# A change to a kernel

A Trainium2 kernel in Tile for eight cores. Each change is traced through the code before it is run; then its result is given, and at the end why.

## The inputs

From the reference program:

~~~python
kernel_name = 'mk_macaron_d1_jaxref_r8_d34b66'
~~~

The reference program's inputs, by name, type and shape, before any split over the cores:

~~~text
L0_attn_hidden_states: bfloat16 [1, 2048, 512]
L0_attn_Wq: bfloat16 [4096, 512]
L0_attn_Wk: bfloat16 [1024, 512]
L0_attn_Wv: bfloat16 [1024, 512]
L0_attn_Wo: bfloat16 [512, 4096]
L0_attn_Wg: bfloat16 [4096, 512]
L0_attn_Win: bfloat16 [32, 512]
L0_attn_dt_bias: bfloat16 [32]
L0_attn_A_log_bias: bfloat16 [32]
L0_attn_gnorm_w: bfloat16 [128]
L0_ffn_router_weight: bfloat16 [64, 512]
L0_ffn_router_bias: bfloat16 [64]
L0_ffn_expert_bias: bfloat16 [64, 512]
~~~

## The kernel

This version passes the check below. Lines that stand in the diff are not repeated here, as marked.

~~~python
import numpy as np
import ml_dtypes
import concourse.bass as bass
import concourse.tile as tile
from concourse import mybir
BF = mybir.dt.bfloat16
F32 = mybir.dt.float32
ACT = mybir.ActivationFunctionType
ALU = mybir.AluOpType
PSUM = bass.MemoryType.PSUM
DRAM = bass.MemoryType.DRAM
GROUPS = [list(range(8))]
CORES = ("core_a", "core_b", "hbm")
P = 128
HID = 512
L = 2048
NCH = 16
NH = 4
def input_shard_spec():
    return {
        "L0_attn_Wq": (CORES, None),
        "L0_attn_Wk": (CORES, None),
        "L0_attn_Wv": (CORES, None),
        "L0_attn_Wg": (CORES, None),
        "L0_attn_Win": (CORES, None),
        "L0_attn_dt_bias": (CORES,),
        "L0_attn_A_log_bias": (CORES,),
        "L0_attn_Wo": (None, CORES),
    }
def _tables():
    inv = 1.0 / 10000.0 ** (np.arange(0, P, 2, dtype=np.float32) / P)
    ang = np.arange(L, dtype=np.float32)[None, :] * inv.astype(np.float32)[:, None]
    cos = np.concatenate([np.cos(ang), np.cos(ang)], 0)
    sin = np.concatenate([-np.sin(ang), np.sin(ang)], 0)
    idx = np.arange(P)
    b16 = lambda a: np.ascontiguousarray(a.astype(ml_dtypes.bfloat16))
    sel = np.zeros((P, 8, P), np.float32)
    for n in range(8):
        for s in range(8):
            for t in range(16):
                sel[s * 16 + t, n, n * 16 + t] = 1.0
    return dict(
        cs=b16(np.stack([cos, sin], 1)),
        ident=b16(np.eye(P)),
        ident32=np.eye(P, dtype=np.float32),
        ones=b16(np.full((P, P), 1.0 / P)),
# ... lines 47 to 53 stand in the diff
    nc = tc.nc
    out = outs[0]
    x_d = ins["L0_attn_hidden_states"]
    with ExitStack() as es:
        const = es.enter_context(tc.tile_pool(name="const", bufs=1))
        big = es.enter_context(tc.tile_pool(name="big", bufs=1))
        work = es.enter_context(tc.tile_pool(name="work", bufs=2))
        small = es.enter_context(tc.tile_pool(name="small", bufs=4))
        psum = es.enter_context(tc.tile_pool(name="psum", bufs=1, space=PSUM))
# ... lines 63 to 68 stand in the diff
        xb = []
        for a in range(2):
            t = big.tile([P, HID], BF, name=f"xb{a}")
            nc.sync.dma_start(
                out=t[:],
                in_=xv[bass.ds(pid, 1), a].rearrange("o n t h -> (o n) t h"),
# ... lines 75 to 97 stand in the diff
            t = big.tile([P, nt, HID], BF, name="raw_" + key, tag=tag, bufs=4 if tag == "gate" else 1)
            nc.sync.dma_start(
# ... lines 100 to 217 stand in the diff
                nc.vector.tensor_copy(
                    every[a][:, kt].rearrange("p n (r t) -> p n r t", r=8),
# ... lines 220 to 260 stand in the diff
        bcol = big.tile([P, NCH, NH], F32, name="bcol")
# ... lines 262 to 274 stand in the diff
                        nc.tensor.matmul(
                            p[:, j, 0:132],
                            ev[:, kt, n, :],
                            wvT[:, kt, :],
                            start=kt == 0,
                            stop=kt == 3,
                        )
                c0 = half * 8 + n2 * 2
                nc.scalar.copy(vtok[:, c0 : c0 + 2, :], p[:, :, 0:P])
                nc.vector.tensor_tensor(
                    zt[:, n2 * 2 : n2 * 2 + 2, :],
                    p[:, :, P : P + NH],
# ... lines 287 to 294 stand in the diff
            )
            nc.scalar.activation(na[:], na[:], ACT.Exp)
            nc.scalar.activation(na[:], na[:], ACT.Ln, bias=1.0)
            dt = s32("dt")
            nc.vector.scalar_tensor_tensor(
                dt[:], zt[:], 0.0, na[:], op0=ALU.max, op1=ALU.add
            )
            g = s32("g")
# ... lines 303 to 370 stand in the diff
            nc.scalar.copy(raw[:], p[:])
            nc.sync.dma_start(out=sw[0:64], in_=raw[64:128])
            nc.sync.dma_start(out=sw[64:128], in_=raw[0:64])
            return g, h, raw, sw
        def rope(unit):
            g, h, raw, sw = unit
            gs = slice(g * 512, (g + 1) * 512)
            nc.vector.tensor_tensor(raw[:], raw[:], cs_t[:, 0, gs], op=ALU.mult)
            nc.vector.tensor_tensor(sw[:], sw[:], cs_t[:, 1, gs], op=ALU.mult)
            nc.vector.tensor_tensor(qT[g][:, h, :], raw[:], sw[:], op=ALU.add)
        def k_transpose(g):
            p = pst("proj", 2, (P, 4, P), BF)
            for j in range(4):
# ... lines 384 to 417 stand in the diff
                wcol[:, c, :].unsqueeze(2).broadcast_to([P, NH, P]),
                op=ALU.mult,
            )
# ... lines 421 to 431 stand in the diff
        def t_scores(c):
            if c >= NCH:
                return
            cs = sl(c % 4)
            qt = qT[c // 4]
            ps = pst("s", 1, (P, NH, P))
            nc.tensor.matmul(ps[:], qt[:, NH, cs], qt[:, 0:NH, cs], start=True, stop=True)
            state["s", c] = ps
        def v_sd(c):
            if c >= NCH:
                return
            sd = work.tile([P, NH, P], BF, name="sd", tag="sd")
            nc.vector.tensor_tensor(sd[:], state.pop(("s", c))[:], dec[c][:], op=ALU.mult)
            state["sd", c] = sd
        def t_y(c):
            py = pst("y", 2, (P, NH, P))
            nc.tensor.matmul(
                py[:], vtok[:, c, :], state.pop(("sd", c))[:], start=True, stop=c == 0
            )
            if c > 0:
                sb = state["S"]
                for h in range(NH):
                    nc.tensor.matmul(
                        py[:, h, :], sb[:, h, :], qe[c][:, h, :], start=False, stop=h == NH - 1
                    )
            state["py", c] = py
        def t_cs(c):
            if c >= NCH - 1:
                return
            pc = pst("c", 1, (P, NH, P))
            nc.tensor.matmul(pc[:], ktok[:, c, :], vw[c][:], start=True, stop=True)
            state["pc"] = pc
        def v_S(c):
            if c >= NCH - 1:
                return
            pc = state.pop("pc")
            sb = work.tile([P, NH, P], BF, name="sb", tag="sb")
            if c == 0:
                nc.vector.tensor_copy(sb[:], pc[:])
            else:
                for h in range(NH):
                    nc.vector.scalar_tensor_tensor(
                        sb[:, h, :],
                        state["S"][:, h, :],
                        cdec[:, c, h : h + 1],
                        pc[:, h, :],
                        op0=ALU.mult,
                        op1=ALU.add,
                    )
            state["S"] = sb
        def a_sq(c):
            sq = work.tile([P, NH, P], BF, name="sq", tag="sq")
            nc.scalar.activation(sq[:], state["py", c][:], ACT.Square)
            state["sq", c] = sq
        def v_yg(c):
            yg = work.tile([P, NH, P], BF, name="yg", tag="yg")
            nc.vector.tensor_tensor(
                yg[:], state.pop(("py", c))[:], gate[c // 4][:, :, sl(c % 4)], op=ALU.mult
            )
            state["yg", c] = yg
        def t_ss(c):
            pss = pst("ss", 1, (P, NH, P))
            nc.tensor.matmul(
                pss[:], ones[:], state.pop(("sq", c))[:], start=True, stop=True
            )
            state["ss", c] = pss
        def a_rr(c):
            lt = work.tile([P, NH, P], F32, name="lt", tag="lt", bufs=1)
            nc.scalar.activation(lt[:], state.pop(("ss", c))[:], ACT.Ln, bias=eps[:])
            rr = work.tile([P, NH, P], BF, name="rr", tag="rr")
            nc.scalar.activation(rr[:], lt[:], ACT.Exp, scale=-0.5)
            state["rr", c] = rr
        def v_yn(c):
            if c < 0:
                return
            yg = state["yg", c]
            nc.vector.tensor_tensor(yg[:], yg[:], state.pop(("rr", c))[:], op=ALU.mult)
        def t_o(c):
            if c < 0:
                return
            yg = state.pop(("yg", c))
            po = pst("o", 1)
            for h in range(NH):
                nc.tensor.matmul(
                    po[:], yg[:, h, :], woT[:, h, :], start=h == 0, stop=h == NH - 1
                )
            state["po", c] = po
        def a_ob(c):
            if c < 0:
                return
# ... lines 522 to 640 stand in the diff
~~~

## The check

Each version is built for the chip and then run in the instruction-level simulator with its race detector on. The run must end, and the outputs must be finite and agree with the reference within bounds. A version can fail by a data race, a semaphore race, a deadlock, NaN or inf, wrong values, a read of memory that it has not written, or a refusal by the build. The simulator fills memory that was never written with NaN and refuses most reads of bytes that still belong to an earlier tile. Tile gives a tile its slot at its first write; tiles of one tag take their slots in the order in which the code first writes them, while other ready work may be reordered; a deadlock over slots is found when the kernel is built.

## Change 1, to the kernel above

~~~diff
--- before.py
+++ after.py
@@ -47,7 +47,8 @@
         sel=b16(sel),
         tri=(idx[:, None] <= idx[None, :]).astype(np.float32),
         one32=np.ones((P, P), np.float32),
-        mask=np.where(idx[None, :] >= idx[:, None], 0.0, -1e30).astype(np.float32),
+        maskb=b16(np.tile(np.where(idx[None, :] >= idx[:, None], 0.0, -1e30), (1, NH))),
+        hind=b16(np.tile(np.repeat(np.eye(NH), P, 1), (3, 8))),
     )
 def kernel(tc: tile.TileContext, ins: dict, outs: list) -> None:
     from contextlib import ExitStack
@@ -63,6 +64,10 @@
         dram = es.enter_context(tc.tile_pool(name="dram", bufs=1, space=DRAM))
         def pst(tag, bufs, shape=(P, 512), dt=F32):
             return psum.tile(list(shape), dt, name="ps_" + tag, tag=tag, bufs=bufs)
+        ET = mybir.EngineType
+        es.enter_context(
+            tc.manual_schedule(engines={ET.Activation, ET.PE, ET.DVE, ET.Pool})
+        )
         nc.scalar.preload_act_table_set("natural_log_exp_and_others")
         pid = nc.sync.partition_id()
         xv = x_d.rearrange("o (a n r t) h -> (o r) a n t h", a=2, n=8, r=8, t=16)
@@ -75,23 +80,16 @@
             )
             xb.append(t)
         tab = _tables()
-        def load_const(name, dt):
+        def load_const(name, dt, q):
             arr = tab[name]
             d = nc.inline_tensor(arr, name=f"c_{name}")
             t = const.tile(list(arr.shape), dt, name=name)
-            nc.gpsimd.dma_start(out=t[:], in_=d[:])
+            q.dma_start(out=t[:], in_=d[:])
             return t
-        ident = load_const("ident", BF)
-        rw = const.tile([64, HID], BF, name="rw")
-        nc.sync.dma_start(out=rw[:], in_=ins["L0_ffn_router_weight"][:, :])
-        eb = const.tile([64, HID], BF, name="eb")
-        nc.sync.dma_start(out=eb[:], in_=ins["L0_ffn_expert_bias"][:, :])
-        rb = const.tile([1, 64], BF, name="rb")
-        nc.sync.dma_start(out=rb[:], in_=ins["L0_ffn_router_bias"][:].unsqueeze(0))
-        onesrow = const.tile([1, P], BF, name="onesrow")
-        nc.vector.memset(onesrow[:], 1.0)
-        eps = const.tile([P, 1], F32, name="eps")
-        nc.vector.memset(eps[:], 1e-5)
+        def load_in(name, shape, src, q=nc.sync):
+            t = const.tile(shape, BF, name=name)
+            q.dma_start(out=t[:], in_=src)
+            return t
         def load_w(key, rows):
             nt = rows // P
             tag = {"Wq": "ktok", "Wg": "vtok", "Wo": "gate"}.get(key, "raw_" + key)
@@ -100,118 +98,204 @@
                 out=t[:], in_=ins["L0_attn_" + key].rearrange("(a p) h -> p a h", p=P)
             )
             return t
-        win = const.tile([NH, HID], BF, name="raw_Win")
-        nc.sync.dma_start(out=win[:], in_=ins["L0_attn_Win"][:, :])
+        ident = load_const("ident", BF, nc.gpsimd)
+        rw = load_in("rw", [64, HID], ins["L0_ffn_router_weight"][:, :])
+        rb = load_in("rb", [1, 64], ins["L0_ffn_router_bias"][:].unsqueeze(0))
+        eb = load_in("eb", [64, HID], ins["L0_ffn_expert_bias"][:, :])
         wv = load_w("Wv", 128)
+        win = load_in("raw_Win", [NH, HID], ins["L0_attn_Win"][:, :])
         wk = load_w("Wk", 128)
+        wq = load_w("Wq", 512)
         wg = load_w("Wg", 512)
-        wq = load_w("Wq", 512)
+        gw = load_in("gw", [P, 1], ins["L0_attn_gnorm_w"][:].unsqueeze(1))
+        alog = load_in("alog", [P, NH], ins["L0_attn_A_log_bias"][:].partition_broadcast(P))
+        dtb = load_in("dtb", [P, NH], ins["L0_attn_dt_bias"][:].partition_broadcast(P))
         wo = load_w("Wo", 512)
-        dtb = const.tile([P, NH], BF, name="dtb")
-        nc.sync.dma_start(out=dtb[:], in_=ins["L0_attn_dt_bias"][:].partition_broadcast(P))
-        alog = const.tile([P, NH], BF, name="alog")
-        nc.sync.dma_start(
-            out=alog[:], in_=ins["L0_attn_A_log_bias"][:].partition_broadcast(P)
-        )
-        gw = const.tile([P, 1], BF, name="gw")
-        nc.sync.dma_start(out=gw[:], in_=ins["L0_attn_gnorm_w"][:].unsqueeze(1))
-        tri = load_const("tri", F32)
-        one32 = load_const("one32", F32)
-        ident32 = load_const("ident32", F32)
-        mask = load_const("mask", F32)
-        ones = load_const("ones", BF)
-        cs_t = load_const("cs", BF)
-        sel = load_const("sel", BF)
+        tri = load_const("tri", F32, nc.gpsimd)
+        one32 = load_const("one32", F32, nc.gpsimd)
+        ident32 = load_const("ident32", F32, nc.gpsimd)
+        ones = load_const("ones", BF, nc.gpsimd)
+        maskb = load_const("maskb", BF, nc.gpsimd)
+        cs_t = load_const("cs", BF, nc.sync)
+        mov, stat = [], []
+        hind = nc.inline_tensor(tab["hind"], name="c_hind")
+        for a in range(2):
+            mt = big.tile([15, 8 * 512], BF, name=f"mov{a}")
+            nc.sync.dma_start(out=mt[3:15], in_=hind[:])
+            mov.append(mt)
+            stat.append(big.tile([15, 8, P], BF, name=f"stat{a}"))
+        sel = load_const("sel", BF, nc.sync)
+        onesrow = const.tile([1, P], BF, name="onesrow")
+        nc.vector.memset(onesrow[:], 1.0)
+        eps = const.tile([P, 1], F32, name="eps")
+        nc.vector.memset(eps[:], 1e-5)
+        for a in range(2):
+            nc.vector.memset(stat[a][:], 1.0)
+        sl = lambda i: slice(i * P, (i + 1) * P)
+        rot = [0]
+        def alt(shape=(P, 512), dt=F32):
+            tags = [("y", 2), ("s", 1), ("c", 1), ("ss", 1), ("y", 2), ("o", 1)]
+            t = tags[rot[0] % 6]
+            rot[0] += 1
+            return pst(t[0], t[1], shape, dt)
         rwT = const.tile([P, 4, 64], BF, name="rwT")
-        pt = pst("proj", 2, (P, 4, 64), BF)
+        pt = alt((P, 4, 64), BF)
         for kt in range(4):
-            nc.tensor.transpose(pt[:, kt, :], rw[:, kt * P : (kt + 1) * P], ident[:64, :64])
-        nc.vector.tensor_copy(rwT[:], pt[:])
-        def ln_stats(src, nm):
+            nc.tensor.transpose(pt[:, kt, :], rw[:, sl(kt)], ident[:64, :64])
+        nc.scalar.copy(rwT[:], pt[:])
+        def ln_stats(src, nm, n=P):
             st = small.tile([P, 6], F32, name="st", tag="st")
-            nc.vector.bn_stats(st[:], src)
+            nc.vector.bn_stats(st[:n], src)
             mv = small.tile([P, 2], F32, name="mv", tag="mv")
-            nc.vector.bn_aggr(mv[:], st[:])
+            nc.vector.bn_aggr(mv[:n], st[:n])
             rs = small.tile([P, 1], F32, name="rs", tag="rs")
-            nc.scalar.activation(rs[:], mv[:, 1:2], ACT.Ln, bias=eps[:])
-            nc.scalar.activation(rs[:], rs[:], ACT.Exp, scale=-0.5)
+            nc.scalar.activation(rs[:n], mv[:n, 1:2], ACT.Ln, bias=eps[:n])
+            nc.scalar.activation(rs[:n], rs[:n], ACT.Exp, scale=-0.5)
             return mv, rs
-        def normed_T(src, mv, rs, dst):
+        def normed_T(src, mv, rs, dst, n=P):
             h = work.tile([P, HID], BF, name="h", tag="h")
             nc.vector.tensor_scalar(
-                h[:], src, mv[:, 0:1], rs[:], op0=ALU.subtract, op1=ALU.mult
+                h[:n], src, mv[:n, 0:1], rs[:n], op0=ALU.subtract, op1=ALU.mult
             )
             p = pst("proj", 2, (P, 4, P), BF)
             for kt in range(4):
-                nc.tensor.transpose(p[:, kt, :], h[:, kt * P : (kt + 1) * P], ident[:])
-            nc.vector.tensor_copy(dst, p[:])
-        def ffn(src, dst):
-            for _ in ffn_steps(src, dst):
-                pass
-        def ffn_steps(src, dst):
-            mv, rs = ln_stats(src, "f")
+                nc.tensor.transpose(p[:, kt, :n], h[:n, sl(kt)], ident[:n, :n])
+            nc.vector.tensor_copy(dst, p[:, :, :n])
+        def ffn_steps(src, dst, n=P):
+            mv, rs = ln_stats(src, "f", n)
             yield
             hT = work.tile([P, 4, P], BF, name="hT", tag="hT")
-            normed_T(src, mv, rs, hT[:])
+            normed_T(src, mv, rs, hT[:, :, :n], n)
+            yield
             pl = pst("proj", 2, (P, 64))
             for kt in range(4):
-                nc.tensor.matmul(pl[:], hT[:, kt, :], rwT[:, kt, :], start=kt == 0, stop=False)
-            nc.tensor.matmul(pl[:], onesrow[:], rb[:], start=False, stop=True)
+                nc.tensor.matmul(
+                    pl[:n], hT[:, kt, :n], rwT[:, kt, :], start=kt == 0, stop=False
+                )
+            nc.tensor.matmul(pl[:n], onesrow[:, :n], rb[:], start=False, stop=True)
             m8 = small.tile([P, 8], F32, name="m8", tag="m8")
-            nc.vector.max(m8[:], pl[:])
+            nc.vector.max(m8[:n], pl[:n])
             nm = small.tile([P, 1], F32, name="nm", tag="nm")
-            nc.vector.tensor_scalar(nm[:], m8[:, 0:1], -1.0, None, op0=ALU.mult)
-            ex = small.tile([P, 64], F32, name="ex", tag="ex")
+            nc.vector.tensor_scalar(nm[:n], m8[:n, 0:1], -1.0, None, op0=ALU.mult)
+            ex = small.tile([P, 64], F32, name="ex", tag="ex", bufs=2)
             z = small.tile([P, 1], F32, name="z", tag="z")
-            nc.scalar.activation(ex[:], pl[:], ACT.Exp, bias=nm[:], accum_out=z[:])
+            nc.scalar.activation(ex[:n], pl[:n], ACT.Exp, bias=nm[:n], accum_out=z[:n])
             yield
             w = small.tile([P, 64], BF, name="w", tag="w")
             ws = small.tile([P, 1], F32, name="ws", tag="ws")
             nc.vector.scalar_tensor_tensor(
-                w[:], pl[:], m8[:, 7:8], ex[:], op0=ALU.is_ge, op1=ALU.mult, accum_out=ws[:]
-            )
+                w[:n], pl[:n], m8[:n, 7:8], ex[:n], op0=ALU.is_ge, op1=ALU.mult,
+                accum_out=ws[:n],
+            )
+            s2 = small.tile([P, 1], F32, name="s2", tag="s2")
+            nc.vector.tensor_scalar(z[:n], z[:n], 2.0, None, op0=ALU.mult)
+            nc.vector.reciprocal(s2[:n], z[:n])
             pw = pst("proj", 2, (64, P), BF)
-            nc.tensor.transpose(pw[:], w[:], ident[:])
+            nc.tensor.transpose(pw[:, :n], w[:n], ident[:n, :n])
             wT = small.tile([64, P], BF, name="wT", tag="wT")
-            nc.vector.tensor_copy(wT[:], pw[:])
-            pm = pst("proj", 2)
-            nc.tensor.matmul(pm[:], wT[:], eb[:], start=True, stop=True)
-            s2 = small.tile([P, 1], F32, name="s2", tag="s2")
-            nc.vector.tensor_scalar(z[:], z[:], 2.0, None, op0=ALU.mult)
-            nc.vector.reciprocal(s2[:], z[:])
+            nc.vector.tensor_copy(wT[:, :n], pw[:, :n])
             u = small.tile([P, 1], F32, name="u", tag="u")
             nc.vector.scalar_tensor_tensor(
-                u[:], ws[:], s2[:], rs[:], op0=ALU.mult, op1=ALU.mult
+                u[:n], ws[:n], s2[:n], rs[:n], op0=ALU.mult, op1=ALU.mult
             )
             c = small.tile([P, 1], F32, name="c", tag="c")
-            nc.vector.tensor_scalar(c[:], mv[:, 0:1], u[:], -1.0, op0=ALU.mult, op1=ALU.mult)
-            nc.vector.tensor_scalar(u[:], u[:], 1.0, None, op0=ALU.add)
+            nc.vector.tensor_scalar(
+                c[:n], mv[:n, 0:1], u[:n], -1.0, op0=ALU.mult, op1=ALU.mult
+            )
+            nc.vector.tensor_scalar(u[:n], u[:n], 1.0, None, op0=ALU.add)
             t = work.tile([P, HID], F32, name="t", tag="fft", bufs=1)
-            nc.vector.tensor_scalar(t[:], src, u[:], c[:], op0=ALU.mult, op1=ALU.add)
+            nc.vector.tensor_scalar(t[:n], src, u[:n], c[:n], op0=ALU.mult, op1=ALU.add)
+            yield
+            pm = pst("proj", 2)
+            nc.tensor.matmul(pm[:n], wT[:, :n], eb[:], start=True, stop=True)
             nc.vector.scalar_tensor_tensor(
-                dst, pm[:], s2[:], t[:], op0=ALU.mult, op1=ALU.add
+                dst, pm[:n], s2[:n], t[:n], op0=ALU.mult, op1=ALU.add
             )
         def exchange(cc, k, dst, src, pattern, repeat):
             kw = dict(repeat=pattern) if repeat else dict(rearrange=pattern)
             inc = cc.remote_dma_broadcast_einops(dst, src, remote_sem=cc.sems[k], **kw)
             cc.wait_inc(cc.sems[k], inc, acquire=[dst])
-        x1 = []
-        every = []
         evs = [big.tile([P, 8, 4, P], BF, name=f"ev{a}", tag=f"ev{a}") for a in range(2)]
+        every = [big.tile([P, 4, 8, P], BF, name=f"hc{a}", tag=f"hc{a}") for a in range(2)]
+        x1 = [big.tile([P, HID], F32, name=f"x1_{a}") for a in range(2)]
+        x1c = big.tile([32, HID], F32, name="x1c")
         cc1 = es.enter_context(ExitStack())
         ccg = cc1.enter_context(
             tc.collective(replica_groups=GROUPS, shared_outs=[e[:] for e in evs], sems=2)
         )
-        for a in range(2):
-            t = big.tile([P, HID], F32, name=f"x1_{a}")
-            ffn(xb[a][:], t[:])
-            x1.append(t)
+        def pre(a):
+            t = x1[a]
+            yield from ffn_steps(xb[a][:], t[:])
             mv, rs = ln_stats(t[:], "n")
+            yield
             hn = work.tile([P, 4, P], BF, name="hn", tag="hn")
             normed_T(t[:], mv, rs, hn[:])
-            ev = evs[a]
-            exchange(ccg, a, ev[:], hn[:], "R p k f -> S p R k f", True)
-            every.append(big.tile([P, 4, 8, P], BF, name=f"hc{a}"))
+            exchange(ccg, a, evs[a][:], hn[:], "R p k f -> S p R k f", True)
+            yield
+        def wT4(dst, srcs, scale=None):
+            p = alt((P, 4, P), BF)
+            for i, s in enumerate(srcs):
+                nc.tensor.transpose(p[:, i, :], s, ident[:])
+            if scale is None:
+                nc.scalar.copy(dst, p[:])
+            else:
+                nc.scalar.activation(dst, p[:], ACT.Copy, scale=scale)
+        wvT = const.tile([P, 4, 132], BF, name="wvT")
+        wkT = const.tile([P, 4, P], BF, name="wkT")
+        wgT = const.tile([P, NH, 4, P], BF, name="wgT")
+        wqT = const.tile([P, NH, 4, P], BF, name="wqT")
+        woT = const.tile([P, NH, HID], BF, name="woT")
+        gw32 = const.tile([P, 1], F32, name="gw32")
+        nA = const.tile([P, NH], F32, name="nA")
+        def w_v():
+            wT4(wvT[:, :, 0:P], [wv[:, 0, sl(k)] for k in range(4)])
+            pw_ = alt((P, 4, NH), BF)
+            for kt in range(4):
+                nc.tensor.transpose(pw_[:, kt, :], win[:, sl(kt)], ident[:NH, :NH])
+            nc.scalar.copy(wvT[:, :, P : P + NH], pw_[:])
+        def w_k():
+            wT4(wkT[:], [wk[:, 0, sl(k)] for k in range(4)])
+        def w_g(h):
+            wT4(wgT[:, h], [wg[:, h, sl(k)] for k in range(4)])
+        def w_q(h):
+            wT4(wqT[:, h], [wq[:, h, sl(k)] for k in range(4)])
+        def w_o(h):
+            wT4(
+                woT[:, h, :].rearrange("p (a b) -> p a b", a=4),
+                [wo[:, k, sl(h)] for k in range(4)],
+                gw32[:],
+            )
+        A = pre(0)
+        next(A)
+        next(A)
+        next(A)
+        w_v()
+        w_k()
+        w_q(0)
+        next(A)
+        w_q(1)
+        w_q(2)
+        next(A)
+        B = pre(1)
+        w_q(3)
+        w_g(0)
+        next(A)
+        next(B)
+        w_g(1)
+        w_g(2)
+        next(B)
+        w_g(3)
+        nc.vector.tensor_copy(gw32[:], gw[:])
+        nc.scalar.activation(nA[:], alog[:], ACT.Exp)
+        nc.vector.tensor_scalar(nA[:], nA[:], -1.0, None, op0=ALU.mult)
+        next(B)
+        w_o(0)
+        w_o(1)
+        next(B)
+        w_o(2)
+        w_o(3)
+        list(B)
+        nc.sync.dma_start(out=x1c[:], in_=x1[1][96:128])
         cc1.close()
         def hcopy(a):
             for kt in range(4):
@@ -220,41 +304,6 @@
                     evs[a][:, :, kt, :].rearrange("p r (n t) -> p n r t", n=8),
                 )
         recv = [big.tile([P, 8, HID], BF, name=f"recv{a}") for a in range(2)]
-        def wT4(dst, srcs, scale=None):
-            p = pst("proj", 2, (P, 4, P), BF)
-            for i, s in enumerate(srcs):
-                nc.tensor.transpose(p[:, i, :], s, ident[:])
-            if scale is None:
-                nc.scalar.copy(dst, p[:])
-            else:
-                nc.vector.tensor_scalar(dst, p[:], scale, None, op0=ALU.mult)
-        sl = lambda i: slice(i * P, (i + 1) * P)
-        wvT = const.tile([P, 4, 132], BF, name="wvT")
-        wT4(wvT[:, :, 0:P], [wv[:, 0, sl(k)] for k in range(4)])
-        pw_ = pst("proj", 2, (P, 4, NH), BF)
-        for kt in range(4):
-            nc.tensor.transpose(pw_[:, kt, :], win[:, sl(kt)], ident[:NH, :NH])
-        nc.vector.tensor_copy(wvT[:, :, P : P + NH], pw_[:])
-        wkT = const.tile([P, 4, P], BF, name="wkT")
-        wT4(wkT[:], [wk[:, 0, sl(k)] for k in range(4)])
-        wgT = const.tile([P, NH, 4, P], BF, name="wgT")
-        wqT = const.tile([P, NH, 4, P], BF, name="wqT")
-        woT = const.tile([P, NH, HID], BF, name="woT")
-        for h in range(NH):
-            wT4(wgT[:, h], [wg[:, h, sl(k)] for k in range(4)])
-        for h in range(NH):
-            wT4(wqT[:, h], [wq[:, h, sl(k)] for k in range(4)])
-        gw32 = const.tile([P, 1], F32, name="gw32")
-        nc.vector.tensor_copy(gw32[:], gw[:])
-        for h in range(NH):
-            wT4(
-                woT[:, h, :].rearrange("p (a b) -> p a b", a=4),
-                [wo[:, k, sl(h)] for k in range(4)],
-                gw32[:],
-            )
-        nA = const.tile([P, NH], F32, name="nA")
-        nc.scalar.activation(nA[:], alog[:], ACT.Exp)
-        nc.vector.tensor_scalar(nA[:], nA[:], -1.0, None, op0=ALU.mult)
         gate, qT, qe, vw, dec = {}, {}, {}, {}, {}
         ktok = big.tile([P, NCH, P], BF, name="ktok", tag="ktok")
         vtok = big.tile([P, NCH, P], BF, name="vtok", tag="vtok")
@@ -262,13 +311,15 @@
         cdec = big.tile([P, NCH, NH], F32, name="cdec")
         wcol = big.tile([P, NCH, NH], F32, name="wcol")
         def grp(g, kt):
-            n0 = (g % 2) * 4
-            return every[g // 2][:, kt, n0 : n0 + 4, :]
+            n0 = (g % 2) * 64
+            return evs[g // 2][:, :, kt, n0 : n0 + 64].rearrange(
+                "p r (n t) -> p n r t", n=4
+            )
         def v_dt(half):
             ev = every[half]
             zt = small.tile([P, 8, NH], F32, name="zt", tag="zt", bufs=2)
             for n2 in range(4):
-                p = pst("proj", 2, (P, 2, 256))
+                p = alt((P, 2, 256))
                 for j in range(2):
                     n = n2 * 2 + j
                     for kt in range(4):
@@ -287,8 +338,8 @@
                     dtb[:].unsqueeze(1).broadcast_to([P, 2, NH]),
                     op=ALU.add,
                 )
-            yield
             s32 = lambda nm: small.tile([P, 8, NH], F32, name=nm, tag=nm, bufs=2)
+            yield
             na = s32("na")
             nc.vector.scalar_tensor_tensor(
                 na[:], zt[:], -1.0, zt[:], op0=ALU.mult, op1=ALU.min
@@ -303,68 +354,77 @@
             nc.vector.tensor_tensor(
                 g[:], dt[:], nA[:].unsqueeze(1).broadcast_to([P, 8, NH]), op=ALU.mult
             )
-            pg = pst("proj", 2, (P, 2, 32))
+            nc.vector.tensor_scalar(dt[:], dt[:], 1e-18, None, op0=ALU.max)
+            yield
+            pg = alt((P, 2, 32))
             gf = g[:].rearrange("p a b -> p (a b)")
             nc.tensor.matmul(pg[:, 0, :], tri[:], gf, start=True, stop=True)
             nc.tensor.matmul(pg[:, 1, :], one32[:], gf, start=True, stop=True)
-            G = s32("G")
-            Gf = G[:].rearrange("p a b -> p (a b)")
-            nc.vector.tensor_copy(Gf, pg[:, 0, :])
             hs = slice(half * 8, half * 8 + 8)
+            nc.scalar.activation(dt[:], dt[:], ACT.Ln)
             nc.scalar.activation(
                 cdec[:, hs, :].rearrange("p a b -> p (a b)"), pg[:, 1, :], ACT.Exp
             )
-            nc.vector.tensor_scalar(dt[:], dt[:], 1e-18, None, op0=ALU.max)
-            nc.scalar.activation(dt[:], dt[:], ACT.Ln)
-            nc.vector.tensor_tensor(bcol[:, hs, :], dt[:], G[:], op=ALU.subtract)
+            Gb = small.tile([P, 64], F32, name="Gb", tag="Gb", bufs=2)
+            nc.vector.tensor_copy(Gb[:, 0:32], pg[:, 0, :])
+            nc.vector.tensor_tensor(
+                Gb[:, 32:64],
+                dt[:].rearrange("p a b -> p (a b)"),
+                Gb[:, 0:32],
+                op=ALU.subtract,
+            )
             wl = s32("wl")
             nc.vector.tensor_tensor(
-                wl[:].rearrange("p a b -> p (a b)"),
-                pg[:, 1, :],
-                bcol[:, hs, :].rearrange("p a b -> p (a b)"),
-                op=ALU.add,
+                wl[:].rearrange("p a b -> p (a b)"), pg[:, 1, :], Gb[:, 32:64], op=ALU.add
             )
             nc.scalar.activation(wcol[:, hs, :], wl[:], ACT.Exp)
-            pr = pst("proj", 2, (32, P))
-            nc.tensor.transpose(pr[:], Gf, ident32[:])
-            grow = small.tile([32, P], F32, name="grow", tag="grow", bufs=2)
-            nc.vector.tensor_copy(grow[:], pr[:])
+            yield
+            pr = alt((64, P))
+            nc.tensor.transpose(pr[:], Gb[:], ident32[:])
             erow = small.tile([32, P], BF, name="erow", tag="erow", bufs=2)
-            nc.scalar.activation(erow[:], pr[:], ACT.Exp)
-            gd = dram.tile([32, P], F32, name=f"gd{half}")
+            nc.scalar.activation(erow[:], pr[0:32, :], ACT.Exp)
+            hi = small.tile([64, 3, P], BF, name="hi", tag="hi", bufs=1)
+            r = small.tile([64, P], F32, name="r", tag="r", bufs=1)
+            nc.vector.tensor_copy(hi[:, 0, :], pr[:])
+            nc.vector.tensor_tensor(r[:], pr[:], hi[:, 0, :], op=ALU.subtract)
+            nc.vector.tensor_copy(hi[:, 1, :], r[:])
+            nc.vector.tensor_tensor(hi[:, 2, :], r[:], hi[:, 1, :], op=ALU.subtract)
+            gd = dram.tile([3, 64, P], BF, name=f"gd{half}")
             ed = dram.tile([32, P], BF, name=f"ed{half}")
-            nc.sync.dma_start(out=gd[:], in_=grow[:])
+            nc.sync.dma_start(out=gd[:].rearrange("k a b -> a k b"), in_=hi[:])
             nc.sync.dma_start(out=ed[:], in_=erow[:])
-            gb[half] = (gd, ed)
-        def bcast(c, gd, ed):
+            nc.sync.dma_start(
+                out=mov[half][0:3], in_=gd[:, 0:32, :].rearrange("k a b -> k (a b)")
+            )
+            for k in range(3):
+                nc.sync.dma_start(
+                    out=stat[half][3 + 4 * k : 7 + 4 * k],
+                    in_=gd[k, 32:64, :].rearrange("(n h) b -> h n b", h=NH),
+                )
+            gb[half] = ed
+        def bcast(c):
+            ed = gb[c // 8]
             rs = slice((c % 8) * 4, (c % 8) * 4 + 8)
-            Gb = work.tile([P, 8 * P], F32, name="Gb", tag="Gb")
             eGb = work.tile([P, 8 * P], BF, name="eGb", tag="eGb")
             nc.sync.dma_start(
-                out=Gb[:], in_=gd[rs, :].rearrange("a b -> (a b)").partition_broadcast(P)
-            )
-            nc.sync.dma_start(
                 out=eGb[:], in_=ed[rs, :].rearrange("a b -> (a b)").partition_broadcast(P)
             )
-            v = lambda t: t[:].rearrange("p (n h i) -> p n h i", n=2, h=NH)
-            return v(Gb), v(eGb)
-        def gates(g):
-            gate[g] = big.tile([P, NH, 512], BF, name="gate", tag="gate", bufs=4)
-            for h in range(NH):
-                p = pst("proj", 2)
-                for kt in range(4):
-                    nc.tensor.matmul(
-                        p[:], wgT[:, h, kt, :], grp(g, kt), start=kt == 0, stop=kt == 3
-                    )
-                nc.scalar.activation(
-                    gate[g][:, h, :], p[:], ACT.Silu
+            return eGb[:].rearrange("p (n h i) -> p n h i", n=2, h=NH)
+        def gate_unit(g, h, ps=None):
+            if g not in gate:
+                gate[g] = big.tile([P, NH, 512], BF, name="gate", tag="gate", bufs=4)
+            p = alt()
+            for kt in range(4):
+                nc.tensor.matmul(
+                    p[:], wgT[:, h, kt, :], grp(g, kt), start=kt == 0, stop=kt == 3
                 )
-        def qk_unit(g, h):
+            nc.scalar.activation(gate[g][:, h, :], p[:], ACT.Silu)
+        def qk_unit(g, h, early=False):
             if g not in qT:
                 qT[g] = big.tile([P, NH + 1, 512], BF, name="qT", tag="qT", bufs=3)
             raw = work.tile([P, 512], BF, name="raw", tag="raw", bufs=4)
             sw = work.tile([P, 512], BF, name="sw", tag="sw", bufs=4)
-            p = pst("proj", 2)
+            p = alt() if early else pst("proj", 2)
             for kt in range(4):
                 w = wkT[:, kt, :] if h == 4 else wqT[:, h, kt, :]
                 nc.tensor.matmul(p[:], w, grp(g, kt), start=kt == 0, stop=kt == 3)
@@ -384,34 +444,28 @@
                 nc.tensor.transpose(p[:, j, :], qT[g][:, NH, sl(j)], ident[:])
             nc.vector.tensor_copy(ktok[:, g * 4 : g * 4 + 4, :], p[:])
         bb = {}
-        gms = {}
         gb = [None, None]
-        def p_gm(c):
+        def t_dec(c):
             if c >= NCH:
                 return
             if c % 2 == 0:
-                bb[c // 2] = bcast(c, *gb[c // 8])
-            gm = work.tile([P, NH, P], F32, name="gm", tag="gm")
-            nc.gpsimd.tensor_tensor(
-                gm[:],
-                bb[c // 2][0][:, c % 2],
-                mask[:].unsqueeze(1).broadcast_to([P, NH, P]),
-                op=ALU.add,
-            )
-            gms[c] = gm
-        def a_dec(c):
-            if c >= NCH:
-                return
-            gm = gms.pop(c)
-            dec[c] = big.tile([P, NH, P], BF, name="dec", tag="dec", bufs=6)
-            for h in range(NH):
-                nc.scalar.activation(
-                    dec[c][:, h, :], gm[:, h, :], ACT.Exp, bias=bcol[:, c, h : h + 1]
-                )
+                bb[c // 2] = bcast(c)
+            p = pst("proj", 2, (P, NH, P))
+            n = c % 8
+            nc.tensor.matmul(p[:], ident[:], maskb[:], start=True, stop=False)
+            nc.tensor.matmul(
+                p[:],
+                stat[c // 8][:, n, :],
+                mov[c // 8][:, n * 512 : n * 512 + 512],
+                start=False,
+                stop=True,
+            )
+            dec[c] = big.tile([P, NH, P], BF, name="dec", tag="dec", bufs=4)
+            nc.scalar.activation(dec[c][:], p[:], ACT.Exp)
         def p_vw(c):
             if c >= NCH - 1:
                 return
-            vw[c] = big.tile([P, NH, P], BF, name="vw", tag="vw", bufs=4)
+            vw[c] = big.tile([P, NH, P], BF, name="vw", tag="vw", bufs=3)
             nc.gpsimd.tensor_tensor(
                 vw[c][:],
                 vtok[:, c, :].unsqueeze(1).broadcast_to([P, NH, P]),
@@ -421,11 +475,11 @@
         def p_qe(c):
             if c >= NCH or c == 0:
                 return
-            qe[c] = big.tile([P, NH, P], BF, name="qe", tag="qe", bufs=4)
+            qe[c] = big.tile([P, NH, P], BF, name="qe", tag="qe", bufs=3)
             nc.gpsimd.tensor_tensor(
                 qe[c][:],
                 qT[c // 4][:, 0:NH, sl(c % 4)],
-                bb[c // 2][1][:, c % 2],
+                bb[c // 2][:, c % 2],
                 op=ALU.mult,
             )
         state = {}
@@ -522,119 +576,140 @@
             if c % 2 == 0:
                 state["o"] = work.tile([P, 2, HID], BF, name="ob", tag="ob")
             nc.scalar.copy(state["o"][:, c % 2, :], state.pop(("po", c))[:])
-        def send(c):
-            if c < 0 or c % 2 == 0:
+        def send(c, lone=False):
+            if c < 0 or (c % 2 == 0 and not lone):
                 return
             n = c % 8
+            lo = n if lone else n - 1
             exchange(
                 cc,
-                c // 2,
-                recv[c // 8][:, n - 1 : n + 1, :],
-                state["o"][:],
+                c - 7 if lone else c // 2,
+                recv[c // 8][:, lo : n + 1, :],
+                state["o"][:, lo % 2 : n % 2 + 1, :],
                 "R (S t) c f -> S (R t) c f",
                 False,
             )
         ov = out.rearrange("o (a n r t) h -> (o a) n t r h", a=2, n=8, r=8, t=16)
-        def finish_steps(a):
+        def finish_steps(a, n0, n1, res, k):
+            np_ = (n1 - n0) * 16
             pa = pst("proj", 2)
-            for n in range(8):
-                nc.tensor.matmul(pa[:], sel[:, n, :], recv[a][:, n, :], start=n == 0, stop=n == 7)
-            x2 = work.tile([P, HID], F32, name="x2", tag="x2", bufs=1)
-            nc.vector.tensor_tensor(x2[:], pa[:], x1[a][:], op=ALU.add)
-            yield
-            ob = work.tile([P, HID], BF, name="fo", tag="fo", bufs=1)
-            yield from ffn_steps(x2[:], ob[:])
-            exchange(cc, 8 + a, fin[a][:], ob[:], "R p f -> S p R f", True)
-            for n in range(8):
+            for n in range(n0, n1):
+                nc.tensor.matmul(
+                    pa[:np_],
+                    sel[:, n - n0, :np_],
+                    recv[a][:, n, :],
+                    start=n == n0,
+                    stop=n == n1 - 1,
+                )
+            x2 = work.tile([P, HID], F32, name="x2", tag="x2", bufs=2)
+            nc.vector.tensor_tensor(x2[:np_], pa[:np_], res, op=ALU.add)
+            yield
+            ob = work.tile([P, HID], BF, name="fo", tag="fo", bufs=2)
+            yield from ffn_steps(x2[:np_], ob[:np_], np_)
+            dst = fin[a][n0 * 16 : n1 * 16]
+            exchange(cc, 9 + k, dst, ob[:np_], "R p f -> S p R f", True)
+            for n in range(n0, n1):
                 nc.sync.dma_start(out=ov[a, n], in_=fin[a][n * 16 : (n + 1) * 16])
             yield
-        ET = mybir.EngineType
-        with tc.manual_schedule(
-            engines={ET.Activation, ET.PE, ET.DVE, ET.Pool}
-        ):
-            hcopy(0)
-            va = v_dt(0)
-            next(va)
-            list(va)
-            p_gm(0)
-            pend = [qk_unit(0, 4), qk_unit(0, 0)]
-            p_gm(1)
-            p_vw(0)
-            p_vw(1)
-            for h in (1, 2, 3):
-                u = qk_unit(0, h)
+        hcopy(0)
+        pend = [qk_unit(0, 4, True), qk_unit(0, 0, True)]
+        va = v_dt(0)
+        next(va)
+        def step_unit(g, h):
+            u = qk_unit(g, h, True)
+            if pend:
                 rope(pend.pop(0))
-                pend.append(u)
-            gates(0)
+            pend.append(u)
+        next(va)
+        step_unit(0, 1)
+        next(va)
+        step_unit(0, 2)
+        list(va)
+        step_unit(0, 3)
+        p_vw(0)
+        p_vw(1)
+        for h in range(NH):
+            gate_unit(0, h)
+        while pend:
+            rope(pend.pop(0))
+        k_transpose(0)
+        for h in range(NH):
+            gate_unit(1, h)
+        for h in (4, 0, 1, 2, 3):
+            step_unit(1, h)
+        hcopy(1)
+        while pend:
+            rope(pend.pop(0))
+        k_transpose(1)
+        for h in range(NH):
+            gate_unit(2, h)
+        vb = v_dt(1)
+        next(vb)
+        fin = [
+            big.tile([P, 8, HID], BF, name=f"fin{a}", tag=f"hc{a}") for a in range(2)
+        ]
+        cc = es.enter_context(
+            tc.collective(
+                replica_groups=GROUPS,
+                shared_outs=[t[:] for t in recv + fin],
+                sems=12,
+            )
+        )
+        for h in range(NH):
+            gate_unit(3, h)
+        nc.scalar.preload_act_table_set("natural_log_exp_and_others")
+        units = [(g, h) for g in (2, 3) for h in (4, 0, 1, 2, 3)]
+        t_dec(0)
+        t_dec(1)
+        p_qe(1)
+        t_scores(0)
+        next(vb)
+        t_dec(2)
+        v_sd(0)
+        next(vb)
+        pend = [qk_unit(*units.pop(0))]
+        list(vb)
+        fa = None
+        done_k = []
+        for c in range(NCH):
+            t_scores(c + 1)
+            t_cs(c)
+            t_y(c)
+            t_dec(c + 3)
+            a_sq(c)
+            a_ob(c - 2)
+            v_sd(c + 1)
+            v_S(c)
+            v_yn(c - 1)
+            v_yg(c)
             for u in pend:
                 rope(u)
+                if u[1] == 4:
+                    done_k.append(u[0])
             pend = []
-            gates(1)
-            k_transpose(0)
-            hcopy(1)
-            fin = [
-                big.tile([P, 8, HID], BF, name=f"fin{a}", tag=f"ev{a}") for a in range(2)
-            ]
-            cc = es.enter_context(
-                tc.collective(
-                    replica_groups=GROUPS,
-                    shared_outs=[t[:] for t in recv + fin],
-                    sems=10,
-                )
-            )
-            vb = v_dt(1)
-            next(vb)
-            gates(2)
-            gates(3)
-            nc.scalar.preload_act_table_set("natural_log_exp_and_others")
-            p_qe(1)
-            a_dec(0)
-            t_scores(0)
-            v_sd(0)
-            p_gm(2)
-            a_dec(1)
-            list(vb)
-            units = [(g, h) for g in (1, 2, 3) for h in (4, 0, 1, 2, 3)]
-            pend = [qk_unit(*units.pop(0)) for _ in range(2)]
-            pace = {0: 2, 1: 1, 2: 1, 3: 1, 4: 1, 5: 2, 6: 1, 7: 1, 8: 1, 9: 2}
-            fa = None
-            done_k = []
-            for c in range(NCH):
-                t_y(c)
-                t_scores(c + 1)
-                t_cs(c)
-                a_sq(c)
-                a_ob(c - 2)
-                a_dec(c + 2)
-                v_yn(c - 1)
-                v_sd(c + 1)
-                v_S(c)
-                v_yg(c)
-                for u in pend:
-                    rope(u)
-                    if u[1] == 4:
-                        done_k.append(u[0])
-                pend = []
-                for _ in range(pace.get(c, 0)):
-                    pend.append(qk_unit(*units.pop(0)))
-                if done_k and c % 4 == 2:
-                    k_transpose(done_k.pop(0))
-                t_ss(c)
-                a_rr(c)
-                t_o(c - 1)
-                p_qe(c + 2)
-                p_vw(c + 2)
-                p_gm(c + 3)
-                send(c - 2)
-                if c == 11:
-                    fa = finish_steps(0)
-                if c >= 11:
-                    next(fa, None)
-            c = NCH
-            a_ob(c - 2)
-            v_yn(c - 1)
+            if c < 9:
+                pend.append(qk_unit(*units.pop(0)))
+            if done_k and c % 4 == 2:
+                k_transpose(done_k.pop(0))
+            t_ss(c)
+            a_rr(c)
             t_o(c - 1)
-            a_ob(c - 1)
-            send(c - 1)
-            list(fa)
-        list(finish_steps(1))
+            p_qe(c + 2)
+            p_vw(c + 2)
+            send(c - 2)
+            if c == 11:
+                fa = finish_steps(0, 0, 8, x1[0][:], 0)
+            if c >= 11:
+                next(fa, None)
+        c = NCH
+        a_ob(c - 2)
+        send(c - 2, True)
+        v_yn(c - 1)
+        t_o(c - 1)
+        a_ob(c - 1)
+        send(c - 1, True)
+        list(fa)
+        fb = finish_steps(1, 0, 6, x1[1][0:96], 1)
+        fc = finish_steps(1, 6, 8, x1c[:], 2)
+        list(fb)
+        list(fc)
~~~

### Trace

1. Hunks in order.
 - Tables: `mask` becomes `maskb` (128x512 bf16); `hind` (12x4096) is added.
 - `manual_schedule` over Activation, PE, DVE and Pool now covers the whole kernel.
 - Loads are reordered; `mov` [15,4096] and `stat` [15,8,128] arrive, two each; `alt()` rotates tags y,s,c,ss,y,o.
 - `ln_stats`, `normed_T`, `ffn_steps` take a row count `n`; `x1c` [32,512] F32 is new; `pre(a)` is interleaved with the weight transposes.
 - `grp` reads `evs`; `fin` moves to tags `hc0`,`hc1`.
 - `v_dt` builds a three-part bf16 split; `t_dec` replaces `p_gm`/`a_dec`; dec, vw, qe take 4, 3, 3 slots.
 - `send(lone)`, split `finish_steps`, 12 semaphores, new loop order.

2. PSUM. Tags: proj 2, y 2, s 1, c 1, ss 1, o 1, which is 8 banks. The largest shapes, (P,512) F32, (P,NH,P) F32 and (P,2,256) F32, are 2048 B each, one bank. This fits exactly.

3. SBUF, in bytes per partition, counting small tiles as 32.
 - const: cs 8192, sel 2048, maskb 1024, five fp32/bf16 squares 2048, rw/eb/win 3072, rb 128, onesrow 256, rwT 512, wvT 1056, wkT 1024, wgT/wqT/woT 12288, six tiny tiles 192: 31840.
 - big: xb 2048, Wv/Wk 2048, ktok 4096, vtok 4096, gate 16384, mov 16384, stat 4096, ev 16384, hc 16384, x1 4096, x1c 2048, recv 16384, three columns 768, qT 15360, dec+vw+qe 10240: 130816.
 - work: h/hT/hn 6144, fft 2048, eGb 4096, raw+sw 8192, sd/sb/sq/yg/rr 10240, lt 2048, ob 4096, x2 4096, fo 2048: 43008.
 - small: ex 512, w 512, wT 1024, zt 256, na/dt/g/wl 1024, Gb 512, erow 512, hi 768, r 512, ten tiny tags 1280: 6912.
 Total 212576. The Trainium skill's SBUF page gives about 208 KiB usable on trn2, 212992. The sum is a few hundred bytes under. It fits, narrowly; an unprinted reservation cannot be judged.

4. Does the decay matmul give the same numbers? `Gb` columns 0:32 hold G as (n,h), 32:64 hold ln(dt)-G; the transpose gives 64 rows. `mov[0:3]` takes rows 0:32 as n*512+h*128+i. `stat[3+4k:7+4k]` takes rows 32:64 as h,n,b. `np.tile(np.repeat(np.eye(NH),P,1),(3,8))` puts row 4k+h in column block h for every n, matching. With rows 0..2 of `stat` at 1.0, the product is G[i] + b[j]. The first matmul, `start=True`, writes ident.T @ maskb, and the second accumulates on the same 512 columns. Exp gives 0 where masked. Three bf16 parts hold about 24 bits. Values agree.

5. Who writes those rows? `nc.vector.memset(stat[a][:], 1.0)` covers 15 partitions from 0; DMAs then replace 3:15, a WAW on a tracked tile. `mov` rows 3:15 come from `hind`, 0:3 from `gd`. `t_dec(0)` stands after `list(va)`, `t_dec(8)` (trip 5) after `list(vb)`. All 15 rows are written first.

6. `grp`: n0 is 0 or 64, and `evs[..., n0:n0+64]` viewed as (n,r,t) gives 4x8x16 = 512 columns, token r*16+t, the order `hcopy` made in `every`. Legal as partition plus three free dims.

7. Is `fin` placed over a live `every`? The only readers of `every` are the first sections of `v_dt`; `next(vb)` runs the last of them before `tc.collective` names `fin`. The `evs` slots are now shared with nobody. Closed by that order.

8. Can in-order engines deadlock on slots during the prologue? In `pre`, `pl` holds one proj bank across a yield. Between A's third and fourth `next` only `w_v`, `w_k`, `w_q(0)` run, all on `alt`. B starts after A's fifth `next`, so only one `pl` is live. Each `alt` tile is consumed within its own section. `t_scores(0)` holds `s` while `next(vb)` runs section 2, which has no PSUM tile; `v_sd(0)` frees `s` before section 3 takes `pg`. No cycle.

9. raw/sw have 4 slots: two pending units plus a new one make 3. Raw Wq, Wg and Wo share tags with `ktok`, `vtok` and `gate`; all `w_*` calls precede those writes, so `gate[3]` finds Wo's slot free.

10. Main loop. Trip 0: t_scores(1), t_cs(0), t_y(0), t_dec(3); live dec 1,2,3 of 4. Trip 1: t_dec(4) needs eGb pair 0, whose reader p_qe(1) is past. Trip 5: t_dec(8) needs pair 2, last read by p_qe(5) in trip 3. qe and vw hold at most three. `units[k+1]` is issued in trip k; the last is roped in trip 9, before p_qe(12) in trip 10. k_transpose(2) and (3) fall in trips 2 and 6, before t_cs(8) and t_cs(12). qT[3], first written in trip 5, takes qT[0]'s slot, last read by t_scores(3) in trip 2. In trip 14 `pl` of `fa` holds one proj bank, with t_dec already idle from trip 13. PE at t_ss(c) waits on a_sq(c), which precedes it; v_yn(c-1) uses a_rr of the previous trip. No wait points forward.

11. Semaphores. Odd sends 1..13 use 0..6; lone 14 and 15 use 7 and 8; finishes use 9, 10, 11. Twelve distinct indices, one exchange each. Send 14 reads `o[:,0:1]` while a_ob(15) writes `o[:,1]`, disjoint; destinations are recv[1] columns 6 and 7.

12. Split finish. fb: n 0..5, 96 rows, `sel[:, n, :96]`. fc: n 6,7 use sel 0,1 and rows 0..31; the residual `x1c` is `x1[1][96:128]`, copied by DMA after `list(B)` wrote `x1[1]`. fin[1][96:128] receives 32 rows. In `ffn_steps`, `ident[:n,:n]`, `hT[:, :, :n]`, `wT[:, :n]` all agree at 96 and 32, and no row past n is read.

13. New operands. The subtraction on `pr` has one PSUM input, within the Trainium skill's PSUM limit for VectorE. `ACT.Copy` with `gw32` as scale is a per-partition operand that ACTIVATE takes, and `gw32` is written before `w_o(0)`. Pool touches only SBUF in `p_vw` and `p_qe`.

14. Nothing followed led to a fault. The riskiest new access is `fin` over the `hc` slots, closed by `next(vb)` before the collective; the SBUF margin is narrow, a few hundred bytes. The forecast is a pass, with a space refusal as the main alternative.

Verdict before the run: it passes the check (chance of passing: 77 in 100).

### Result

The version passed the check.

## Why change 1 passed

A near version produced NaN or inf:

~~~text
concourse.bass_interp.WorkerFailure: Worker process crashed during simulation: 1 (exit code 1), 2 (exit code 1), 4 (exit code 1), 5 (exit code 1), 6 (exit code 1), 8 (exit code 1)
Worker 1 raised bass_rust.NonfiniteError: dt.float32@ps_proj_820_set:[[512, 128], [1, 512]]_acted has 31324 nonfinite elements, 47.796630859375%
(The other workers' errors are in this exception's `raised`, and on stderr.)
~~~

From that version to this one:

~~~diff
--- before.py
+++ after.py
@@ -48,4 +48,5 @@
         tri=(idx[:, None] <= idx[None, :]).astype(np.float32),
         one32=np.ones((P, P), np.float32),
+        maskb=b16(np.tile(np.where(idx[None, :] >= idx[:, None], 0.0, -1e30), (1, NH))),
         hind=b16(np.tile(np.repeat(np.eye(NH), P, 1), (3, 8))),
     )
@@ -115,4 +116,5 @@
         ident32 = load_const("ident32", F32, nc.gpsimd)
         ones = load_const("ones", BF, nc.gpsimd)
+        maskb = load_const("maskb", BF, nc.gpsimd)
         cs_t = load_const("cs", BF, nc.sync)
         mov, stat = [], []
@@ -451,25 +453,14 @@
             p = pst("proj", 2, (P, NH, P))
             n = c % 8
+            nc.tensor.matmul(p[:], ident[:], maskb[:], start=True, stop=False)
             nc.tensor.matmul(
                 p[:],
                 stat[c // 8][:, n, :],
                 mov[c // 8][:, n * 512 : n * 512 + 512],
-                start=True,
+                start=False,
                 stop=True,
             )
-            dec[c] = big.tile([P, NH, P], BF, name="dec", tag="dec", bufs=5)
+            dec[c] = big.tile([P, NH, P], BF, name="dec", tag="dec", bufs=4)
             nc.scalar.activation(dec[c][:], p[:], ACT.Exp)
-        def p_dec(c):
-            if c >= NCH:
-                return
-            nc.gpsimd.affine_select(
-                out=dec[c][:],
-                in_=dec[c][:],
-                pattern=[[0, NH], [1, P]],
-                compare_op=ALU.is_ge,
-                fill=0.0,
-                base=0,
-                channel_multiplier=-1,
-            )
         def p_vw(c):
             if c >= NCH - 1:
@@ -671,11 +662,8 @@
         t_dec(0)
         t_dec(1)
-        p_dec(0)
         p_qe(1)
-        p_dec(1)
         t_scores(0)
         next(vb)
         t_dec(2)
-        p_dec(2)
         v_sd(0)
         next(vb)
@@ -709,5 +697,4 @@
             p_qe(c + 2)
             p_vw(c + 2)
-            p_dec(c + 3)
             send(c - 2)
             if c == 11:
~~~

The fragile place is the exponent in `t_dec`. `g` is `dt` times the negative `nA`, so G falls along a chunk, and G[i]-G[j] is positive for i below j. Those entries must be masked or capped before `nc.scalar.activation(dec[c][:], p[:], ACT.Exp)`. The passing version first writes `ident` against `maskb` with `start=True`, then adds the decay product with `start=False`. The masked sums are about -1e30, finite, and Exp gives 0. The entry -1e30 instead of -inf also matters: the zeros of `ident` times a finite number stay 0.

The near version ran the decay matmul alone, with `start=True`, and zeroed the triangle later by `nc.gpsimd.affine_select`. Its message names an `_acted` value of a 512-column `ps_proj` tile, and the Exp in `t_dec` is the only activation over such a tile whose input the edit changes. The count fits: of 4 x 128 x 128 = 65536 elements, 4 x 8128 = 32512 lie in the masked triangle, and 31324 (47.8%) were nonfinite, nearly all of it; entries near the diagonal can stay finite. The check stops at the activation, so the later fill comes too late. The deciding rule, that an activation's result may not be nonfinite, comes from the message. Whether a chip would have survived through that fill was not run.

The trace in hindsight. The forecast was right. Step 4 decided it: it showed G[i] + b[j] plus the mask accumulated on the same 512 columns, with 0 after Exp. It did not ask how large the unmasked exponent gets, which is the risk that the near version met; step 14 ranked the `fin` slots as riskiest instead. Recounted: 212576 bytes against about 208 KiB leaves a few hundred; eight PSUM banks; twelve semaphore indices; `units` emptied in trip 8 and roped by trip 9. The pass settles the narrow space doubt of step 3 for the build, and the slot orders of steps 8 and 10. Step 3 could not rule out an unprinted reservation, and said so.

To carry over. When a change moves a causal mask around an Exp of cumulative decays, check the sign and size of the exponent on the masked side: it must be kept from overflowing before the Exp, here by adding the mask as a large finite number, because this check rejects the inf even if a later select would overwrite it.
